# A change to a kernel

A Trainium2 kernel in raw Bass. Each change is traced through the code before it is run; then its result is given, and at the end why.

## The inputs

From the reference program:

~~~python
kernel_name = 'mk_flamingo_gated_d1_seqx_r2_308a24'
~~~

The reference program's inputs, by name, type and shape:

~~~text
x: float32 [4, 1024, 512]
ctx_768: float32 [4, 2048, 384]
g_xattn: float32 [1]
g_ffn: float32 [1]
L0_xattn_Wq: float32 [512, 512]
L0_xattn_bq: float32 [512]
L0_xattn_Wk: float32 [384, 512]
L0_xattn_bk: float32 [512]
L0_xattn_Wv: float32 [384, 512]
L0_xattn_bv: float32 [512]
L0_xattn_Wo: float32 [512, 512]
L0_xattn_bo: float32 [512]
L0_ffn_ln_gamma: float32 [512]
L0_ffn_ln_beta: float32 [512]
L0_ffn_fc1_q: int32 [512, 2048]
L0_ffn_fc1_scales: float32 [4, 2048]
L0_ffn_fc1_bias: float32 [2048]
L0_ffn_fc2_q: int32 [2048, 512]
L0_ffn_fc2_scales: float32 [16, 512]
L0_ffn_fc2_bias: float32 [512]
~~~

## The kernel

This version passes the check below. Parts that the changes do not touch are left out, as marked.

~~~python
from contextlib import ExitStack
import concourse.bass as bass
from concourse import mybir
ALU = mybir.AluOpType
ACT = mybir.ActivationFunctionType
AX_X = mybir.AxisListType.X
F32 = mybir.dt.float32
F32R = mybir.dt.float32r
I32 = mybir.dt.int32
P = 128
BANK = 512
HEADS = 16
D = 32
# ... lines 14 to 17 left out
def need(eng, sem, value):
    if isinstance(value, int) and value <= 0:
        return
    eng.wait_ge(sem, value)
# ... lines 22 to 31 left out
    for base in range(first):
        for slot in range(unroll):
            step(base, slot)
    with eng.Fori(first, bodies - last) as base:
        for slot in range(unroll):
# ... lines 37 to 39 left out
class Core:
# ... lines 41 to 43 left out
    def sb(self, ctx, name, shape, dt=F32):
        return ctx.enter_context(self.nc.sbuf_tensor(name, shape, dt))
    def sem(self, ctx, name):
        return ctx.enter_context(self.nc.semaphore(name))
# ... lines 48 to 55 left out
def project_queries(k, A, x, wq, bq, qT_d):
    nc, ps = k.nc, k.ps
    B, SQ, C = x.shape
    KT = C // P
    CH = B * SQ // BANK
    PER = SQ // BANK
# ... lines 62 to 64 left out
    with ExitStack() as ctx:
        sb = lambda name, shape, dt=F32: k.sb(ctx, "pq_" + name, shape, dt)
        sem = lambda name: k.sem(ctx, "pq_" + name)
# ... lines 68 to 102 left out
        block = ctx.enter_context(nc.Block())
        @block.gpsimd
# ... lines 105 to 122 left out
        @block.sync
# ... lines 124 to 145 left out
        @block.tensor
# ... lines 147 to 172 left out
        @block.scalar
# ... lines 174 to 195 left out
        @block.vector
# ... lines 197 to 242 left out
def project_keys_values(k, A, ctx_in, wk, bk, wv, bv, kT_d, v_d):
    nc, ps = k.nc, k.ps
    B, SK, CK = ctx_in.shape
# ... lines 246 to 248 left out
    PER = SK // BANK
    TT = BANK // P
    OUT = MT + TT
    rows = ctx_in.rearrange("b (t p) c -> (b t) p c", p=P)
    with ExitStack() as ctx:
        sb = lambda name, shape, dt=F32: k.sb(ctx, "kv_" + name, shape, dt)
        sem = lambda name: k.sem(ctx, "kv_" + name)
# ... lines 256 to 286 left out
        block = ctx.enter_context(nc.Block())
        @block.gpsimd
# ... lines 289 to 294 left out
        @block.sync
        def _(sp):
            def step(base, slot):
                par = slot % 2
                if (s := at(base, slot, 0, PER, CH)) is not None:
                    need(sp, c_turned, KT * (s - 1))
                    sp.dma_start(c_in[par][:, :, :], rows[bass.ds(TT * s, TT)].rearrange("t p c -> p t c")) \
# ... lines 302 to 323 left out
        @block.tensor
# ... lines 325 to 363 left out
        @block.scalar
# ... lines 365 to 371 left out
                if (c := at(base, slot, 1, 2, CH)) is not None:
                    par = (slot - 1) % 2
                    need(act, stored[par], 48 * (base + (slot - 1) // 2))
                    need(act, bound_done, 2 * MT * (c - 1))
                    if isinstance(c, int) and c == 0:
                        act.wait_ge(w_in, 64)
                    for m in range(MT):
                        need(act, kv_done, OUT * c + m + 1)
                        act.activation(k_hi[par][:, m, :], ps[:, 4 + m, :], ACT.Identity, bias=k_bias[:, m:m + 1]) \
                            .then_inc(khi_done, 1)
            run_steps(act, step, CH, 2, first=2, tail=1)
        @block.vector
        def _(dve):
            def prepare_weights():
                dve.wait_ge(w_in, 64)
                for i in range(2):
                    dve.tensor_copy(w_hi[i][:, :, :], w[i][:, :, :]).then_inc(setup, 1)
                for i in range(2):
                    dve.wait_ge(setup, i + 1)
                    dve.tensor_tensor(w_lo[i][:, :, :], w[i][:, :, :], w_hi[i][:, :, :].bitcast(F32),
                                      ALU.subtract).then_inc(setup, 1)
            def step(base, slot):
                if (s := at(base, slot, 0, 2, CH)) is not None:
                    need(dve, kv_done, OUT * (s - 1))
                    for kt in range(KT):
                        need(dve, chi_done, KT * s + kt + 1)
                        dve.tensor_tensor(cT_lo[slot][:, kt, :], ps[:, kt, :], cT_hi[slot][:, kt, :].bitcast(F32),
                                          ALU.subtract).then_inc(clo_done, 1)
                    if isinstance(s, int) and s == 0:
                        prepare_weights()
                if (c := at(base, slot, 1, 2, CH)) is not None:
                    par = (slot - 1) % 2
                    need(dve, stored[par], 48 * (base + (slot - 1) // 2))
                    for m in range(MT):
                        dve.wait_ge(khi_done, MT * c + m + 1)
                        hi = k_hi[par][:, m, :].bitcast(F32)
                        dve.scalar_tensor_tensor(k_lo[par][:, m, :], ps[:, 4 + m, :], k_bias[:, m:m + 1], hi,
                                                 ALU.add, ALU.subtract).then_inc(klo_done, 1)
                        need(dve, finite_done, MT * c + m)
                        dve.scalar_tensor_tensor(A["not_finite"][:, :], hi, 0.0, A["not_finite"][:, :], ALU.mult,
                                                 ALU.add).then_inc(finite_done, 1)
                    for t in range(TT):
                        dve.wait_ge(kv_done, OUT * c + MT + t + 1)
                        dve.tensor_tensor(v_out[par][:, :, D * t:D * (t + 1)],
                                          ps[:, 4 + t, :].rearrange("p (h d) -> p h d", d=D),
                                          v_bias[:, :].rearrange("p (h d) -> p h d", d=D), ALU.add) \
                            .then_inc(v_done, 1)
            run_steps(dve, step, CH, 2, first=2, tail=1)
            dve.wait_ge(finite_done, MT * CH)
            dve.wait_ge(bound_done, 2 * MT * CH)
            dve.tensor_reduce(ends[:, 0:1], A["q_sq_sum"][:, :], AX_X, ALU.max).then_inc(path, 1)
            dve.tensor_reduce(ends[:, 1:2], A["k_sq_sum"][:, :], AX_X, ALU.max).then_inc(path, 1)
            dve.tensor_reduce(ends[:, 3:4], A["not_finite"][:, :], AX_X, ALU.add).then_inc(path, 1)
            dve.memset(one_row[:, :], 1.0).then_inc(path, 1)
            dve.wait_ge(path, 4)
            dve.tensor_tensor(ends[:, 2:3], ends[:, 3:4], ends[:, 3:4], ALU.not_equal).then_inc(path, 1)
            dve.wait_ge(path_pe, 1)
            dve.tensor_reduce(found[:, 0:3], ps[0:1, 0, 0:3 * P].rearrange("p (i n) -> p i n", n=P), AX_X,
                              ALU.max).then_inc(path, 1)
            dve.wait_ge(path, 6)
            dve.tensor_tensor(pick[:, 0:1], found[:, 0:1], found[:, 1:2], ALU.mult).then_inc(path, 1)
            dve.wait_ge(path, 7)
            dve.tensor_scalar(pick[:, 1:2], pick[:, 0:1], (0.99 * CLAMP / D) ** 2, None, ALU.is_gt).then_inc(path, 1)
            dve.tensor_scalar(pick[:, 2:3], found[:, 2:3], -CLAMP, CLAMP, ALU.mult, ALU.add).then_inc(path, 1)
            dve.wait_ge(path, 9)
            dve.tensor_tensor(A["clip_path"][:, :], pick[:, 1:2], found[:, 2:3], ALU.max).then_inc(path, 1)
            dve.wait_ge(path_pe, 2)
            dve.tensor_copy(A["clip_high"][:, :], ps[:, 1, 0:1]).then_inc(path, 1)
            dve.wait_ge(path, 11)
            dve.tensor_scalar(A["clip_low"][:, :], A["clip_high"][:, :], -1.0, None, ALU.mult).then_inc(path, 1)
def attend(k, A, shape, qT_d, kT_d, v_d, oT_d, sum_d, inv_d, w1_raw, fc1_q, fc1_scales, w1_loaded):
    nc, ps = k.nc, k.ps
    B, SQ, SK = shape
    N_HEADS = B * HEADS
    HALVES = SQ // BANK
    QT = BANK // P
    PER_HEAD = HALVES * QT
    BUFS = 3
    UNROLL = BUFS * PER_HEAD
    BODY = UNROLL // QT
# ... lines 452 to 458 stand in the diff
    GP_ADDS = 5
    PARTS = 3 * D
    assert SK == 4 * BANK and HALVES == 2 and KVT == 16
    assert BODY * KVT % RING == 0
    def key_bank(lane, kv):
        return 4 + (KVT * lane + kv) % RING
    def unit_at(base, slot, lag):
        if at(base, slot, lag, UNROLL, STEPS) is None:
            return None, None, None
        return BODY * base + (slot - lag) // QT, (slot - lag) // QT % BODY, (slot - lag) % QT
    with ExitStack() as ctx:
        sb = lambda name, shape, dt=F32: k.sb(ctx, "at_" + name, shape, dt)
        sem = lambda name: k.sem(ctx, "at_" + name)
        k_stack = [sb(f"k_stack{i}", [P, SK], F32R) for i in range(BUFS)]
        q_stack = [sb(f"q_stack{i}", [P, SQ], F32R) for i in range(BUFS)]
        v_head = [sb(f"v_head{i}", [P, KVT, D]) for i in range(BUFS)]
        probT = [sb(f"probT{i}", [P, KVT, BANK]) for i in range(2)]
        gp_sum = [sb(f"gp_sum{i}", [P, 2, BANK]) for i in range(2)]
        half_max = sb("half_max", [P, BODY * QT, 2])
        row_max = sb("row_max", [P, QT])
        neg_pair = sb("neg_pair", [P, QT, 2])
        neg_lo = sb("neg_lo", [P, QT, 1])
        neg = sb("neg", [P, D], F32R)
        turned = [sb(f"turned{i}", [P, D]) for i in range(HALVES)]
        partial = sb("partial", [P, BANK])
        result = [sb(f"result{i}", [P, BANK]) for i in range(2)]
        ident_r = sb("ident_r", [P, P], F32R)
        ones = sb("ones", [P, D])
        ones_wide = sb("ones_wide", [P, BANK])
        clipped = sb("clipped", [P, 2 * BANK])
        wide = sb("wide", [P, 2, QT, P], F32R)
        neg_rows = [sb(f"neg_rows{i}", [P, BANK]) for i in range(2)]
        shifted = [sb(f"shifted{i}", [P, BANK]) for i in range(2)]
        const = sem("const")
        qk_loaded = [sem(f"qk_loaded{i}") for i in range(BUFS)]
        v_loaded = [sem(f"v_loaded{i}") for i in range(BUFS)]
# ... lines 495 to 501 stand in the diff
        clip_done = sem("clip_done")
        shift_done = sem("shift_done")
        exp_done = sem("exp_done")
        gp_added = sem("gp_added")
        pv_done = sem("pv_done")
        partial_done = sem("partial_done")
        partial_read = sem("partial_read")
        fold_done = sem("fold_done")
        gather_done = sem("gather_done")
        stored = [sem(f"stored{i}") for i in range(2)]
        sums_in = sem("sums_in")
        inverted = sem("inverted")
        block = ctx.enter_context(nc.Block())
        EARLY = N_HEADS - HEADS
        early_sums = [t[0:EARLY * HALVES, :] for t in (clipped[:, 0:BANK], clipped[:, BANK:2 * BANK], ones_wide)]
        def by_path(eng, steps):
            clipping = eng.value_load(A["clip_path"][0:1, 0:1], min_val=0, max_val=1)
            with eng.If(clipping > 0):
                steps(eng, True)
            with eng.Else():
                steps(eng, False)
        @block.gpsimd
        def _(pool):
            def step(base, lane):
                unit = BODY * base + lane
                if isinstance(unit, int) and unit >= UNITS:
                    return
                pairs = probT[lane % 2]
                need(pool, fold_done, unit - 1)
                pool.wait_ge(exp_done, KVT * unit + 4)
                pool.tensor_tensor(gp_sum[lane % 2][:, :, :], pairs[:, 0:2, :], pairs[:, 2:4, :], ALU.add) \
                    .then_inc(gp_added, 1)
                for i in range(1, GP_ADDS):
                    pool.wait_ge(exp_done, KVT * unit + 2 * i + 4)
                    pool.wait_ge(gp_added, GP_ADDS * unit + i)
                    pool.tensor_tensor(gp_sum[lane % 2][:, :, :], gp_sum[lane % 2][:, :, :],
                                       pairs[:, 2 * i + 2:2 * i + 4, :], ALU.add).then_inc(gp_added, 1)
            pool.memset(ones[:, :], 1.0).then_inc(const, 1)
            pool.memset(ones_wide[:, :], 1.0).then_inc(const, 1)
            run_steps(pool, step, UNITS, BODY, first=1)
        @block.sync
        def _(sp):
            def lay_out_maxima(head, slot, half):
                unit = HALVES * head + half
                sp.wait_ge(split_done, SPLITS * (unit + 1))
                rows = q_stack[slot][PARTS:PARTS + 2, BANK * half:BANK * (half + 1)].bitcast(F32) \
# ... lines 548 to 554 stand in the diff
                    r = bass.ds(D * n, D)
                    for g in range(3):
                        rows = slice(D * g, D * (g + 1))
                        sp.dma_start(q_stack[slot][rows, :].bitcast(F32), qT_d[g // 2][r, :]) \
                            .then_inc(qk_loaded[slot], 16)
                        sp.dma_start(k_stack[slot][rows, :].bitcast(F32), kT_d[g % 2][r, :]) \
                            .then_inc(qk_loaded[slot], 16)
                    need(sp, pv_done, HALVES * (n - BUFS + 1))
                    sp.dma_start(v_head[slot][:, :, :].rearrange("p t d -> p (t d)"),
                                 v_d[bass.ds(n, 1)].rearrange("h p n -> (h p) n")).then_inc(v_loaded[slot], 16)
                if (n := at(base, slot, 2, BUFS, N_HEADS)) is not None:
                    lay_out_maxima(n, (slot - 2) % BUFS, 1)
                if (n := at(base, slot, BUFS, BUFS, N_HEADS)) is not None:
                    last = isinstance(n, int) and n == N_HEADS - 1
                    for half in range(HALVES):
                        if last and half == 0:
                            load_early_sums()
                        if last and half == 1:
                            sp.wait_ge(inverted, 3)
                            sp.dma_start(inv_d[0:EARLY, :].rearrange("h (a n) -> (h a) n", n=BANK), early_sums[0]) \
                                .then_inc(sums_in, 16)
                        sp.wait_ge(gather_done, HALVES * n + half + 1)
                        cols = slice(BANK * half, BANK * (half + 1))
                        sp.dma_start(oT_d[bass.ds(D * n, D), cols], result[half][0:D, :]).then_inc(stored[half], 16)
                        for i in range(3):
                            sp.dma_start(sum_d[i][bass.ds(n, 1), cols], result[half][D * (i + 1):D * (i + 1) + 1, :]) \
                                .then_inc(stored[half], 16)
                if (n := at(base, slot, 1, BUFS, N_HEADS)) is not None:
                    lay_out_maxima(n, (slot - 1) % BUFS, 0)
            def load_early_sums():
                for half in range(HALVES):
                    sp.wait_ge(stored[half], 64 * EARLY)
                sp.wait_ge(const, 4 + 2 * BUFS)
                sp.wait_ge(max_done, 2 * STEPS)
                for i in range(3):
# ... lines 590 to 597 stand in the diff
            def scores(base, slot, n):
                s = at(base, slot, 0, UNROLL, STEPS)
                if s is None:
                    return
                buf = slot // PER_HEAD
                rows = slice(P * (slot % PER_HEAD), P * (slot % PER_HEAD + 1))
                if n == 0 and slot % PER_HEAD == 0:
                    pe.wait_ge(qk_loaded[buf], 96 * base + 96)
                if n % 2 == 0:
                    need(pe, max_done, 2 * (s - 1) + n // 2 + 1)
                mm = pe.matmul(ps[:, n, :], q_stack[buf][0:PARTS, rows],
                               k_stack[buf][0:PARTS, BANK * n:BANK * (n + 1)], start=True, stop=True)
                if n % 2:
                    mm.then_inc(score_done, 1)
            def keys(base, slot, i):
                unit, lane, r = unit_at(base, slot, KEYS)
                if unit is None:
                    return
# ... lines 616 to 622 stand in the diff
                q = BANK * (lane % HALVES)
                pe.matmul(ps[:, key_bank(lane, kv), :],
                          k_stack[buf][0:rows, P * kv:P * (kv + 1)], q_stack[buf][0:rows, q:q + BANK],
                          start=True, stop=True).then_inc(tile_done, 1)
            def spread_maxima(base, slot):
                unit, lane, r = unit_at(base, slot, TURN)
                if unit is None or r or not clipping:
                    return
                pe.wait_ge(split_done, SPLITS * (unit + 1))
                need(pe, gather_done, unit - 1)
                for t in range(QT):
                    cols = slice(P * t, P * (t + 1))
                    for part in range(2):
                        mm = pe.matmul(ps[:, 7, cols], wide[:, part, t, :], ident_r[:, :],
                                       start=(part == 0), stop=(part == 1))
                mm.then_inc(row_turned, 1)
            def values(base, slot, lag, rounds):
                unit, lane, r = unit_at(base, slot, lag)
                if unit is None or r:
                    return
                buf = lane // HALVES
                pe.wait_ge(exp_done, KVT * unit + 4 * rounds[-1] + 4)
                if rounds[0] == 0:
                    n_loads = (BODY * base + (slot - lag) // QT) // HALVES // BUFS if isinstance(base, int) else \
                        base + (slot - lag) // UNROLL
                    pe.wait_ge(v_loaded[buf], 16 * n_loads + 16)
                    need(pe, gather_done, unit)
                    if clipping and not (isinstance(unit, int) and unit + 1 >= UNITS):
                        pe.wait_ge(row_copied, unit + 2)
                for r in rounds:
                    for g in range(4):
                        mm = pe.matmul(ps[D * g:D * (g + 1), 7, :], v_head[buf][:, 4 * r + g, :],
                                       probT[lane % 2][:, 4 * r + g, :], start=(r == 0), stop=(r == QT - 1))
                if rounds[-1] == QT - 1:
                    mm.then_inc(pv_done, 1)
            def fold_values(base, slot):
                unit, lane, r = unit_at(base, slot, SUMS)
                if unit is None or r:
                    return
                pe.wait_ge(partial_done, unit + 1)
                pe.matmul(ps[0:D, 7, :], A["fold"][:, :], partial[:, :], start=True, stop=True)
                for g in range(1, 4):
                    mm = pe.matmul(ps[D * g:D * (g + 1), 7, :], ones[:, :], probT[lane % 2][:, KVT - 5 + g, :],
                                   start=True, stop=False)
                mm.then_inc(partial_read, 1)
            def last_sums(base, slot):
                unit, lane, r = unit_at(base, slot, FOLD)
                if unit is None or r:
                    return
                pe.wait_ge(gp_added, GP_ADDS * (unit + 1))
                for g, tile in ((1, probT[lane % 2][:, KVT - 1, :]), (2, gp_sum[lane % 2][:, 0, :]),
                                (3, gp_sum[lane % 2][:, 1, :])):
                    mm = pe.matmul(ps[D * g:D * (g + 1), 7, :], ones[:, :], tile, start=False, stop=True)
# ... lines 676 to 683 stand in the diff
                values(base, slot, PV[1], (2, 3))
# ... lines 685 to 692 stand in the diff
        def _(pe):
            pe.wait_ge(const, 4 + 2 * BUFS)
            by_path(pe, pe_steps)
        def act_steps(act, clipping):
            def exps(base, slot, i):
                unit, lane, r = unit_at(base, slot, KEYS)
                if unit is None:
                    return
                kv = 4 * r + i
                if kv == 0:
                    need(act, fold_done, unit - 1)
                    need(act, gp_added, GP_ADDS * (unit - 1))
                if clipping:
                    act.wait_ge(shift_done, KVT * unit + kv + 1)
                    src = shifted[kv % 2][:, :]
                else:
                    act.wait_ge(tile_done, KVT * unit + kv + 1)
                    src = ps[:, key_bank(lane, kv), :]
                act.activation(probT[lane % 2][:, kv, :], src, ACT.Exp).then_inc(exp_done, 1)
            def copy_maxima(base, slot):
                unit, lane, r = unit_at(base, slot, TURN)
                if unit is None or r or not clipping:
                    return
                act.wait_ge(row_turned, unit + 1)
                need(act, shift_done, KVT * (unit - 1))
                act.copy(neg_rows[lane % 2][:, :], ps[:, 7, :]).then_inc(row_copied, 1)
            def copy_partial(base, slot):
                unit, lane, r = unit_at(base, slot, PV[1])
                if unit is None or r:
                    return
                act.wait_ge(pv_done, unit + 1)
                need(act, partial_read, unit)
                act.copy(partial[:, :], ps[:, 7, :]).then_inc(partial_done, 1)
            def gather(base, slot):
                unit, lane, r = unit_at(base, slot, FOLD)
                if unit is None or r:
                    return
                act.wait_ge(fold_done, unit + 1)
                heads_before = (BODY * base + (slot - FOLD) // QT) // HALVES if isinstance(base, int) else \
                    BUFS * base + (slot - FOLD) // PER_HEAD
                need(act, stored[lane % 2], 64 * heads_before)
                act.copy(result[lane % 2][:, :], ps[:, 7, :]).then_inc(gather_done, 1)
            def step(base, slot):
                exps(base, slot, 0)
                exps(base, slot, 1)
                copy_partial(base, slot)
                copy_maxima(base, slot)
                gather(base, slot)
                exps(base, slot, 2)
                exps(base, slot, 3)
            run_steps(act, step, STEPS, UNROLL, first=1, tail=TAIL)
        @block.scalar
        def _(act):
            act.dma_start(w1_raw[1][:, :, :], fc1_q.rearrange("(k p) n -> p k n", p=P)).then_inc(w1_loaded, 16)
            act.dma_start(w1_raw[0][:, :], fc1_scales.rearrange("k n -> (k n)").partition_broadcast(P)) \
                .then_inc(w1_loaded, 16)
            by_path(act, act_steps)
        def dve_steps(dve, clipping):
            def maxima(slot, s, half):
                dve.wait_ge(score_done, 2 * s + half + 1)
                dst = half_max[:, slot, half:half + 1]
                src = ps[:, 2 * half:2 * half + 2, :].rearrange("p b n -> p (b n)")
                if clipping:
                    need(dve, max_done, 2 * s + half)
                    dve.tensor_scalar(clipped[:, :], src, A["clip_high"][:, 0:1], None, ALU.min, ALU.max,
                                      accum_out=dst).then_inc(max_done, 1)
                else:
                    dve.tensor_reduce(dst, src, AX_X, ALU.max).then_inc(max_done, 1)
            def split_maxima(base, slot):
                if slot % QT != QT - 1 or at(base, slot, 0, UNROLL, STEPS) is None:
                    return
                unit, first = BODY * base + slot // QT, slot - (QT - 1)
                n = SPLITS * unit
                half = slot // QT % HALVES
                pair = half_max[:, first:first + QT, :]
                dve.wait_ge(max_done, 2 * QT * (unit + 1))
                need(dve, split_done, n)
                if clipping:
                    dve.scalar_tensor_tensor(row_max[:, :], pair[:, :, 0], A["clip_low"][:, 0:1], pair[:, :, 1],
                                             ALU.max, ALU.max).then_inc(split_done, 1)
                    dve.wait_ge(split_done, n + 1)
                    need(dve, row_turned, unit)
                    dve.tensor_scalar(neg[:, 0:QT], row_max[:, :], -1.0, None, ALU.mult).then_inc(split_done, 1)
                    dve.wait_ge(split_done, n + 2)
                    dve.scalar_tensor_tensor(neg[:, QT:2 * QT], row_max[:, :], -1.0, neg[:, 0:QT].bitcast(F32),
                                             ALU.mult, ALU.subtract).then_inc(split_done, 1)
                    dve.wait_ge(split_done, n + 3)
                    for part in range(2):
                        dve.tensor_copy(wide[:, part, :, :], neg[:, QT * part:QT * (part + 1)].bitcast(F32).unsqueeze(2)
                                        .to_broadcast([P, QT, P])).then_inc(split_done, 1)
                else:
                    dve.tensor_reduce(neg_pair[:, :, 0], pair, AX_X, ALU.max, negate=True).then_inc(split_done, 1)
                    dve.tensor_reduce(neg_pair[:, :, 1].bitcast(F32R), pair, AX_X, ALU.max).then_inc(split_done, 1)
                    dve.tensor_reduce(neg[:, 0:QT], pair, AX_X, ALU.max, negate=True).then_inc(split_done, 1)
                    dve.wait_ge(split_done, n + 2)
                    dve.tensor_reduce(neg_lo[:, :, 0], neg_pair[:, :, :], AX_X, ALU.add).then_inc(split_done, 1)
# ... lines 789 to 795 stand in the diff
                if unit is None or not clipping:
                    return
                kv = 4 * r + i
                n = KVT * unit + kv
                dve.wait_ge(tile_done, n + 1)
                need(dve, exp_done, n - 1)
                dve.tensor_scalar(shifted[kv % 2][:, :], ps[:, key_bank(lane, kv), :],
                                  A["clip_high"][:, 0:1], A["clip_low"][:, 0:1], ALU.min, ALU.max) \
                    .then_inc(clip_done, 1)
                dve.wait_ge(clip_done, n + 1)
                dve.wait_ge(row_copied, unit + 1)
                dve.tensor_tensor(shifted[kv % 2][:, :], shifted[kv % 2][:, :], neg_rows[lane % 2][:, :],
                                  ALU.add).then_inc(shift_done, 1)
            def step(base, slot):
                s = at(base, slot, 0, UNROLL, STEPS)
                if s is not None:
                    maxima(slot, s, 0)
                shift(base, slot, 0)
                shift(base, slot, 1)
                if s is not None:
                    maxima(slot, s, 1)
                split_maxima(base, slot)
                shift(base, slot, 2)
                shift(base, slot, 3)
            run_steps(dve, step, STEPS, UNROLL, first=1, tail=TAIL if clipping else 0)
        @block.vector
        def _(dve):
            dve.tensor_copy(ident_r[:, :], A["ident"][:, :]).then_inc(const, 1)
            dve.memset(neg[:, :].bitcast(F32), 0.0).then_inc(const, 1)
            dve.wait_ge(const, 4)
            for stack in k_stack:
                for n in range(SK // BANK // 2):
                    dve.tensor_copy(stack[PARTS:PARTS + 2, 2 * BANK * n:2 * BANK * (n + 1)].rearrange(
                        "p (a n) -> p a n", a=2), ones_wide[PARTS:PARTS + 2, :].unsqueeze(1)
                        .to_broadcast([2, 2, BANK])).then_inc(const, 1)
            by_path(dve, dve_steps)
            dve.wait_ge(sums_in, 48)
            for i in range(1, 3):
                need(dve, inverted, i - 1)
                dve.tensor_tensor(early_sums[0], early_sums[0], early_sums[i], ALU.add).then_inc(inverted, 1)
            dve.wait_ge(inverted, 2)
            dve.reciprocal(early_sums[0], early_sums[0]).then_inc(inverted, 1)
def restore_weight(dve, temp, codes, scales, restored):
    dve.scalar_tensor_tensor(temp, codes, -ZERO_POINT, scales, ALU.add, ALU.mult).then_inc(restored, 1)
def second_norm_roots(act, A, small, tiles, end, root):
    act.wait_ge(end, 2)
    act.activation(small[:, 1, :], small[:, 0, :], ACT.Sqrt, bias=A["eps"][:, 0:1]).then_inc(root, 1)
    act.wait_ge(end, 5)
    act.activation(A["root2"][:, tiles], small[:, 4, :], ACT.Sqrt, bias=A["eps"][:, 0:1]).then_inc(root, 1)
def second_norm_coefs(dve, A, small, tiles, end, root):
    dve.tensor_copy(small[:, 0, :], A["mv_all"][:, tiles, 1]).then_inc(end, 1)
    dve.tensor_copy(A["mean1"][:, tiles], A["mv_all"][:, tiles, 0]).then_inc(end, 1)
    dve.wait_ge(root, 1)
    dve.reciprocal(small[:, 2, :], small[:, 1, :]).then_inc(end, 1)
    dve.wait_ge(end, 3)
    dve.tensor_tensor(small[:, 3, :], small[:, 0, :], small[:, 2, :], ALU.mult).then_inc(end, 1)
    dve.wait_ge(end, 4)
    dve.tensor_tensor(small[:, 4, :], small[:, 3, :], small[:, 2, :], ALU.mult).then_inc(end, 1)
    dve.wait_ge(root, 2)
    dve.reciprocal(small[:, 5, :], A["root2"][:, tiles]).then_inc(end, 1)
    dve.tensor_scalar(A["keep2"][:, tiles], A["root2"][:, tiles], A["tanhs"][:, 1:2], None, ALU.mult).then_inc(end, 1)
    dve.wait_ge(end, 6)
    dve.tensor_tensor(A["norm12"][:, tiles], small[:, 2, :], small[:, 5, :], ALU.mult).then_inc(end, 1)
def project_out(k, A, x, oT_d, sum_d, inv_d, wo, bo, g_attn, g_ffn, x1_d, x_keep, w1_raw, w1, w1_loaded, ff_in):
    nc, ps = k.nc, k.ps
    B, SQ, C = x.shape
    KT, TT = C // P, BANK // P
    CH = B * SQ // BANK
    STORED = CH - 2
    PER = SQ // BANK
    x_rows = x.rearrange("b (t p) c -> (b t) p c", p=P)
    gamma, beta, b1, b2 = ff_in
    with ExitStack() as ctx:
        sb = lambda name, shape, dt=F32: k.sb(ctx, "po_" + name, shape, dt)
        sem = lambda name: k.sem(ctx, "po_" + name)
        w_hi = sb("w_hi", [P, KT, C], F32R)
        w_lo = sb("w_lo", [P, KT, C], F32R)
        gates = sb("gates", [P, 2])
        bias_raw = sb("bias_raw", [2, C])
        bias_hi = sb("bias_hi", [2, C], F32R)
# ... lines 876 to 914 left out
        block = ctx.enter_context(nc.Block())
# ... lines 916 to 919 left out
        @block.gpsimd
# ... lines 921 to 927 left out
        @block.sync
        def _(sp):
            def load_outputs(s):
                batch, half, par = s // PER, s % PER, s % 2
                cols = slice(BANK * half, BANK * (half + 1))
# ... lines 933 to 979 left out
        @block.tensor
# ... lines 981 to 996 left out
        @block.scalar
# ... lines 998 to 1011 left out
        @block.vector
# ... lines 1013 to 1078 left out
def feed_forward(k, A, x1_d, x_in, raws, weights, fc2_q, fc2_scales, out):
# ... lines 1080 to 1092 left out
    with ExitStack() as ctx:
        sb = lambda name, shape, dt=F32: k.sb(ctx, "ff_" + name, shape, dt)
        sem = lambda name: k.sem(ctx, "ff_" + name)
# ... lines 1096 to 1129 left out
        block = ctx.enter_context(nc.Block())
        COEFS, NORM, TURN = 5, 6, 10
# ... lines 1132 to 1152 left out
        @block.sync
# ... lines 1154 to 1179 left out
        @block.tensor
        def _(pe):
            def step(base, slot):
                if (s := at(base, slot, 0, UNROLL, STEPS)) is not None:
# ... lines 1184 to 1197 left out
                    if TURN <= f < TURN + KT and (c := next_chunk(base, slot)) is not None:
                        turn(pe, c, f - TURN)
# ... lines 1200 to 1226 left out
        @block.scalar
        def _(act):
            def step(base, slot):
                if (s := at(base, slot, 0, UNROLL, STEPS)) is not None:
# ... lines 1231 to 1240 left out
                    if TURN <= f < TURN + KT and (c := next_chunk(base, slot)) is not None:
                        shape_h(act, c, f - TURN)
# ... lines 1243 to 1247 left out
        @block.gpsimd
# ... lines 1249 to 1255 left out
        @block.vector
        def _(dve):
# ... lines 1258 to 1291 left out
            def step(base, slot):
                if (s := at(base, slot, 0, UNROLL, STEPS)) is not None:
# ... lines 1294 to 1308 left out
                    if c is not None:
# ... lines 1310 to 1315 left out
                        if TURN <= f < TURN + KT:
                            split_h(par, c, f - TURN)
# ... lines 1318 to 1340 left out
def gated_cross_attention_block(nc, x, ctx_768, g_xattn, g_ffn, wq, bq, wk, bk, wv, bv, wo, bo,
                                ln_gamma, ln_beta, fc1_q, fc1_scales, fc1_bias, fc2_q, fc2_scales, fc2_bias, out):
    B, SQ, C = x.shape
# ... lines 1344 to 1399 left out
~~~

## The check

Each version is built for the chip and then run in the instruction-level simulator with its race detector on. The run must end, and the outputs must be finite and agree with the reference within bounds. A version can fail by a data race, a semaphore race, a deadlock, NaN or inf, wrong values, a read of memory that it has not written, or a refusal by the build. The simulator fills memory that was never written with NaN and refuses most reads of bytes that still belong to an earlier tile.

## Change 1, to the kernel above

~~~diff
--- before.py
+++ after.py
@@ -452,7 +452,7 @@
     STEPS = N_HEADS * PER_HEAD
     UNITS = N_HEADS * HALVES
     KVT = SK // P
-    TURN, KEYS, PV, SUMS, FOLD = 6, 7, (10, 11), 12, 13
+    TURN, KEYS, PV, SUMS, FOLD = 7, 8, (11, 12), 13, 14
     TAIL = FOLD + 1 - QT
     RING = 3
     SPLITS = 6
@@ -495,7 +495,7 @@
         score_done = sem("score_done")
         max_done = sem("max_done")
         split_done = sem("split_done")
-        row_loaded = sem("row_loaded")
+        row_loaded = [sem(f"row_loaded{i}") for i in range(HALVES)]
         row_turned = sem("row_turned")
         row_copied = sem("row_copied")
         tile_done = sem("tile_done")
@@ -548,7 +548,7 @@
                     .rearrange("w (t g r) -> w t g r", t=QT, g=P // D)
                 for g in range(P // D):
                     block = turned[half][D * g:D * g + 2 * QT, :]
-                    sp.dma_start(rows[:, :, g, :], block).then_inc(row_loaded, 16)
+                    sp.dma_start(rows[:, :, g, :], block).then_inc(row_loaded[half], 16)
             def step(base, slot):
                 if (n := at(base, slot, 0, BUFS, N_HEADS)) is not None:
                     need(sp, tile_done, HALVES * KVT * (n - BUFS + 1))
@@ -590,8 +590,8 @@
                     sp.dma_start(early_sums[i], sum_d[i][0:EARLY, :].rearrange("h (a n) -> (h a) n", n=BANK)) \
                         .then_inc(sums_in, 16)
             run_steps(sp, step, N_HEADS, BUFS, first=2, tail=BUFS)
-            sp.wait_ge(row_loaded, 64 * UNITS)
             for half in range(HALVES):
+                sp.wait_ge(row_loaded[half], 64 * N_HEADS)
                 sp.wait_ge(stored[half], 64 * N_HEADS)
             sp.wait_ge(sums_in, 64)
         def pe_steps(pe, clipping):
@@ -616,7 +616,7 @@
                 kv = 4 * r + i
                 buf, rows = lane // HALVES, PARTS if clipping else PARTS + 2
                 if kv == 0:
-                    pe.wait_ge(row_loaded, 64 * (unit + 1))
+                    pe.wait_ge(row_loaded[lane % HALVES], 64 * (BUFS * base + lane // HALVES + 1))
                     if clipping:
                         pe.wait_ge(row_copied, unit + 1)
                 need(pe, exp_done, KVT * unit + kv - RING + 1)
@@ -676,8 +676,8 @@
                 mm.then_inc(fold_done, 1)
             def step(base, slot):
                 scores(base, slot, 0)
+                scores(base, slot, 1)
                 keys(base, slot, 0)
-                scores(base, slot, 1)
                 keys(base, slot, 1)
                 spread_maxima(base, slot)
                 values(base, slot, PV[0], (0, 1))
@@ -685,8 +685,8 @@
                 fold_values(base, slot)
                 last_sums(base, slot)
                 scores(base, slot, 2)
+                scores(base, slot, 3)
                 keys(base, slot, 2)
-                scores(base, slot, 3)
                 keys(base, slot, 3)
             run_steps(pe, step, STEPS, UNROLL, first=1, tail=TAIL)
         @block.tensor
@@ -789,7 +789,7 @@
                     dve.wait_ge(split_done, n + 4)
                     dve.tensor_reduce(neg[:, QT:2 * QT], neg_lo[:, :, :], AX_X, ALU.max).then_inc(split_done, 1)
                 dve.wait_ge(split_done, n + 5)
-                need(dve, row_loaded, 64 * (unit - 1))
+                need(dve, row_loaded[half], 64 * (BUFS * base + slot // PER_HEAD))
                 dve.transpose(turned[half][:, :], neg[:, :].bitcast(F32)).then_inc(split_done, 1)
             def shift(base, slot, i):
                 unit, lane, r = unit_at(base, slot, KEYS)
~~~

### Trace

1. Hunks in order.
 - TURN, KEYS, PV, SUMS and FOLD each grow by one, and TAIL goes from 10 to 11.
 - `row_loaded` becomes two semaphores, one per half.
 - The layout DMAs increment `row_loaded[half]`.
 - SP's final drain waits on each half for `64 * N_HEADS`.
 - PE's `keys` waits on `row_loaded[lane % HALVES]` with a new target.
 - `scores` 1 and 3 move ahead of `keys` 0 and 2 (banks 0 to 3 against 4 to 6).
 - DVE's wait before `dve.transpose(turned[half]...)` gets a per-half target.

2. Lags. HALVES = 2, QT = 4, so PER_HEAD = 8, UNROLL = 24 and BODY = 6. Every stage behind the scores moves by one, so KEYS to PV stays 3 and PV to FOLD stays 3. The last fold is at step 4(UNITS-1)+14 = STEPS+10, which STEPS + TAIL = STEPS+11 steps cover. Clipping is the tight case: split of unit u at step 4u+3 needs `row_turned` u, and the spread of unit u-1 is at step 4(u-1)+7 = 4u+3, in PE order ahead of `scores` 2 and 3 of that step. DVE needs those scores before the split anyway, so the order closes.

3. Increments per half. `lay_out_maxima(n, slot, half)` issues P // D = 4 DMAs of 16, so one head adds 64 to each half's semaphore. After head h is laid out the value is 64(h+1). The drain target `64 * N_HEADS` agrees.

4. DVE target `64 * (BUFS * base + slot // PER_HEAD)`. Split runs at lag 0, with slot from 3 to 23, so slot // 8 is 0 to 2 and the head is 3*base + slot // 8. At base 0, slot 3 the target is 0; at base 1, slot 3 it is 192, meaning heads 0 to 2 of that half are loaded. That is exactly the earlier reader of `turned[half]`. This one is right.

5. Score reordering. `scores(base, slot, 1)` has no wait of its own, and n = 3 follows n = 2 likewise. PE order is kept for the pair in banks 0/1 and in 2/3; keys use `key_bank` 4 to 6. Nothing new is shared.

6. PE target `64 * (BUFS * base + lane // HALVES + 1)`. Here the lag is KEYS = 8, and `unit_at` returns lane as `(slot - lag) // QT % BODY`, wrapped modulo 6, while unit is `BODY * base + (slot - lag) // QT`, not wrapped. Does the target still name the unit's head when slot < 8?
 - Base 0, slot 8: unit 0, lane 0, target 64. Correct.
 - Base 0, slot 12: unit 1, lane 1, half 1, target 64. Correct.
 - Base 0, slot 16: unit 2, lane 2, target 128. Correct; slot 20, unit 3, also 128.
 - Base 1, slot 0: (0-8)//4 = -2, so unit = 6-2 = 4, which is head 2, half 0. Lane = -2 % 6 = 4, so the target is 64*(3+2+1) = 384. Head 2 requires only 192.
 - Base 1, slot 4: unit 5, lane 5, again 384 instead of 192.

7. Can 384 arrive? It needs half 0 of heads 0 to 5. Head 5's half 0 is unit 10, whose scores are steps 40 to 43, namely base 1, slots 16 to 19. PE stands at base 1, slot 0, inside `keys(base, slot, 0)`, after `scores` 0 and 1 of step 24. Its queue is in order, so no later score is issued. DVE gets `score_done` only up to the first half of step 24, so it cannot run split of unit 6, at step 27. SP's `sp.wait_ge(split_done, SPLITS * (unit + 1))` for head 3 never opens. `row_loaded[0]` can reach at most 3*64 = 192. PE waits for 384, for ever.

8. Is this trip reached? `at` at base 1, slot 0, lag 8 is step 16, and STEPS is at least 16*8 = 128, so unit 4 is real. The wait sits outside `if clipping`, so both branches have it. `run_steps` is partly left out, but `unit_at` fixes base as a body index, as do `96 * base + 96` and `BUFS * base` in `gather`. That same `gather` uses the unwrapped `(slot - FOLD) // PER_HEAD`, which goes negative as needed; the new line does not.

9. SP's other waits in body 0. Storing head n-3 needs gather at step 8n-6, and half 1 of head n-2, used by keys at 8n-4, is laid out earlier in the same SP step. No earlier stop is seen there.

10. Weighing. The rest of the change counts correctly. The PE wait overshoots by three heads for the two units that spill into the next body, and PE itself must produce what it waits for. The stop is certain on every schedule, in the second body. Forecast: deadlock.

Verdict before the run: it deadlocks (chance of passing: 3 in 100).

### Result

The version deadlocked.

~~~text
DeadlockException: Deadlock detected!
simulate(): machine quiescent with 8 timeline(s) still parked — deadlock:
  Core 0: PE waits for SP, SP waits for PE.
  The program has branches, so an instruction said to be still to come may never run.
  Core 0: PE is stuck at I-17777 (FusedRegOps, just before kernel.py:624): at_row_loaded0 (Sem149) is 192 and must be >= 384. SP I-3363 (DMACopy, kernel.py:551) would add 16, but comes 13 instructions after I-3346, where SP is stuck; 27 more instructions would add to it.
  Core 0: SP is stuck at I-3346 (DMACopy, kernel.py:563): at_pv_done (Sem158) is 3 and must be >= 4. PE I-6013 (Matmult, kernel.py:654) would add 1, but comes 12 instructions after I-17777, where PE is stuck; 10 more instructions would add to it.
  Core 0: ACT is stuck at I-8284 (Activation, kernel.py:711): at_tile_done (Sem153) is 64 and must be >= 65. PE I-5994 (Matmult, kernel.py:624) would add 1, but comes 1 instruction after I-17777, where PE is stuck; 159 more instructions would add to it.
  Core 0: PL is stuck at I-2970 (TensorTensor, kernel.py:532): at_exp_done (Sem156) is 64 and must be >= 68. ACT I-8284 (Activation, kernel.py:711) would add 1, but ACT is stuck at it; 159 more instructions would add to it.
  Core 0: DVE is stuck at I-11514 (TensorReduce, kernel.py:760): at_score_done (Sem146) is 49 and must be >= 50. PE I-5977 (Matmult, kernel.py:608) adds 1 on each pass of its loop, and PE is stuck in that loop 
~~~

## Trying a fix

Steps 6 and 7 found this. `at_row_loaded0` at 192 against 384 is PE's own wait in `keys` on entering body 1. The repair takes the head from the unwrapped `(slot - KEYS) // PER_HEAD`; `lane` stays for half and buffer. No other printed target wraps.

~~~diff
--- before.py
+++ after.py
@@ -617,5 +617,5 @@
                 buf, rows = lane // HALVES, PARTS if clipping else PARTS + 2
                 if kv == 0:
-                    pe.wait_ge(row_loaded[lane % HALVES], 64 * (BUFS * base + lane // HALVES + 1))
+                    pe.wait_ge(row_loaded[lane % HALVES], 64 * (BUFS * base + (slot - KEYS) // PER_HEAD + 1))
                     if clipping:
                         pe.wait_ge(row_copied, unit + 1)
~~~

At base 1, slots 0 and 4 the quotient is -1, so each half's target is 192, which the layouts of heads 0 to 2 supply; slots 8, 16 and later keep their targets. The next head's increments follow DVE's wait for all earlier ones of that half, so the count stays safe. The risk is a fault from the longer lags or moved scores that the stop hid; the printed waits close, so that weighs little. Chance of passing: 91 in 100.

The patched version passed the check.

The patched version passed, so the run bears out this cause and shows no second fault behind the stop; it was not run on a chip. The patch cures the fault: PE still waits for its own unit's layout DMAs, with the right count. It gives up nothing of the change, since the per-half semaphores, the longer lags and the moved scores all stay. No other printed place needs mending.

## Why change 1 failed

The rule, from the code, is that a wait target must name the head of its unit even when the lag reaches into the preceding body. `unit_at` wraps the lane, which suits the choice of buffer and half, and leaves the unit unwrapped. Before the change the target was `64 * (unit + 1)`, built on the unwrapped unit, so it was right in every body.

A chip would hang too: the code holds the increment behind the wait on PE.

The trace in hindsight. The forecast was right, and step 6 decided it; the passing run of the patched version agrees, as only that target was altered.

The message places SP ahead of the `split_done` wait that step 7 names: it is parked at the `pv_done` wait before head 4's `v_head` load, with 3 against 4. The missing increment comes from PE's `values` at step 24, behind PE's own wait, so the cycle still closes on that wait, here between PE and SP alone.

Step 9 covered SP's stores but not that `pv_done` wait. Step 8 took base as a body index from `unit_at` and other lines, since `run_steps` is partly left out; the printed 384 agrees with base 1. Step 7's `score_done` "up to the first half of step 24" is the 49 of the message.

To carry over. When a wait target in a software-pipelined loop is rebuilt on another index, evaluate it at the slots below the lag in the second body, where an index wrapped by modulo no longer agrees with the unwrapped unit.
